# A change to a kernel

A Trainium2 kernel in raw Bass. Each change is traced through the code before it is run; then its result is given, and at the end why.

## The inputs

From the reference program:

~~~python
kernel_name = 'mk_decoder_postln_d4_seqx_r8_cb5e9e'
~~~

The reference program's inputs, by name, type and shape:

~~~text
x: float32 [32, 128, 128]
ctx_768: float32 [32, 77, 96]
mask_BxS_bf1: bool [32, 128]
mask_BxS2_bf1: bool [32, 77]
L0_attn_W_Q: float32 [32, 128, 32]
L0_attn_W_K: float32 [32, 128, 32]
L0_attn_W_V: float32 [256, 128, 1]
L0_attn_W_O: float32 [256, 1, 128]
L0_attn_b_Q: float32 [32, 32]
L0_attn_b_K: float32 [32, 32]
L0_attn_b_V: float32 [256, 1]
L0_attn_virtual_k: float32 [16, 32, 32]
L0_attn_virtual_v: float32 [16, 256, 1]
L0_xattn_Wq: float32 [128, 512]
L0_xattn_Wk: float32 [96, 512]
L0_xattn_Wv: float32 [96, 512]
L0_xattn_Wo: float32 [512, 128]
L0_xattn_bo: float32 [128]
L0_ffn_norm_scale: float32 [128]
L0_ffn_gate_w: float32 [128, 8]
L0_ffn_gate_b: float32 [8]
L0_ffn_mlp1_w: float32 [8, 128, 512]
L0_ffn_mlp1_b: float32 [8, 512]
L0_ffn_mlp2_w: float32 [8, 256, 128]
L0_ffn_mlp2_b: float32 [8, 128]
L1_attn_Wq: float32 [128, 128]
L1_attn_bq: float32 [128]
L1_attn_Wk: float32 [128, 128]
L1_attn_bk: float32 [128]
L1_attn_Wv: float32 [128, 128]
L1_attn_bv: float32 [128]
L1_attn_Wo: float32 [128, 128]
L1_attn_bo: float32 [128]
L1_xattn_w_q: float32 [128, 128]
L1_xattn_b_q: float32 [128]
L1_xattn_w_k: float32 [96, 128]
L1_xattn_b_k: float32 [128]
L1_xattn_w_v: float32 [96, 128]
L1_xattn_b_v: float32 [128]
L1_xattn_w_o: float32 [128, 128]
L1_xattn_b_o: float32 [128]
L1_ffn_router_w: float32 [128, 8]
L1_ffn_w1: float32 [8, 128, 128]
L1_ffn_w2: float32 [8, 128, 128]
L1_ffn_shared_gate_up: float32 [128, 256]
L1_ffn_shared_down: float32 [128, 128]
L1_ffn_shared_gate_w: float32 [128, 1]
L2_attn_Wq: float32 [128, 1024]
L2_attn_Wk: float32 [128, 1024]
L2_attn_Wv: float32 [128, 1024]
L2_attn_Wg: float32 [128, 1024]
L2_attn_bg: float32 [1024]
L2_attn_Wo: float32 [1024, 128]
L2_attn_ln1_w: float32 [128]
L2_attn_ln1_b: float32 [128]
L2_attn_ln2_w: float32 [128]
L2_attn_ln2_b: float32 [128]
L2_attn_W1: float32 [128, 512]
L2_attn_b1: float32 [512]
L2_attn_W2: float32 [512, 128]
L2_attn_b2: float32 [128]
L2_xattn_Wq: float32 [128, 128]
L2_xattn_Wk: float32 [96, 128]
L2_xattn_Wv: float32 [96, 128]
L2_xattn_W_film_in: float32 [128, 256]
L2_xattn_b_film_in: float32 [256]
L2_xattn_W_film_out: float32 [128, 256]
L2_xattn_b_film_out: float32 [256]
L2_xattn_g_norm_in: float32 [128]
L2_xattn_b_norm_in: float32 [128]
L2_xattn_g_norm_out: float32 [128]
L2_xattn_b_norm_out: float32 [128]
L2_xattn_g_ffn: float32 [128]
L2_xattn_b_ffn: float32 [128]
L2_xattn_W1: float32 [128, 512]
L2_xattn_b1: float32 [512]
L2_xattn_W2: float32 [512, 128]
L2_xattn_b2: float32 [128]
L2_xattn_log_dt: float32 [128]
L2_xattn_A_re: float32 [128, 64]
L2_xattn_A_im: float32 [128, 64]
L2_xattn_C_re: float32 [128, 64]
L2_xattn_C_im: float32 [128, 64]
L2_xattn_D_skip: float32 [128]
L2_xattn_mod_gate: float32 []
L2_ffn_Wg: float32 [128, 8]
L2_ffn_W1: float32 [8, 128, 512]
L2_ffn_b1: float32 [8, 512]
L2_ffn_W2: float32 [8, 512, 128]
L2_ffn_b2: float32 [8, 128]
L3_attn_Wq: float32 [128, 128]
L3_attn_bq: float32 [128]
L3_attn_Wk: float32 [128, 128]
L3_attn_bk: float32 [128]
L3_attn_Wv: float32 [128, 128]
L3_attn_bv: float32 [128]
L3_xattn_Wq: float32 [128, 128]
L3_xattn_bq: float32 [128]
L3_xattn_Wk: float32 [128, 96]
L3_xattn_bk: float32 [128]
L3_xattn_Wv: float32 [128, 96]
L3_xattn_bv: float32 [128]
L3_xattn_Wo: float32 [128, 128]
L3_xattn_bo: float32 [128]
L3_ffn_scale: float32 [128]
L3_ffn_centroids: float32 [8, 128]
L3_ffn_up_w: float32 [8, 128, 512]
L3_ffn_down_w: float32 [8, 256, 128]
~~~

## The kernel

This version passes the check below. Parts that the changes do not touch are left out, as marked.

~~~python
import math
from collections import namedtuple
from contextlib import ExitStack, contextmanager
import concourse.bass as bass
from concourse import mybir
ACT = mybir.ActivationFunctionType
ALU = mybir.AluOpType
AXX = mybir.AxisListType.X
F32 = mybir.dt.float32
U8 = mybir.dt.uint8
BF16 = mybir.dt.bfloat16
B_ALL = 32
P = 128
NB = 8
GB = 4
NG = NB // GB
GT = GB * P
L = 77
# ... lines 19 to 39 left out
def bc(ap, shape):
    return ap.broadcast_to(shape)
def pe_transpose4(nc, tiles, bank, ident):
    for j, t in enumerate(tiles):
        ins = nc.tensor.transpose(bank[:, j * P:(j + 1) * P], t, ident)
    return ins
def dve_ln_stats(nc, dve, E, s, k, src):
    st, mv = E.ln_stats[k % 8], E.ln_mv[k % 8]
    for b in range(GB):
        ins = nc.vector.bn_stats(st[:, b, :], src[:, b, :])
    ins.then_inc(s.ln_stats, 1)
    dve.wait_ge(s.ln_stats, k + 1)
    for b in range(GB):
        ins = nc.vector.bn_aggr(mv[:, b, :], st[:, b, :])
    ins.then_inc(s.ln_var, 1)
def dve_ln_apply(nc, dve, E, s, k, src, dst, scale=None, shift=None):
    mv, rstd = E.ln_mv[k % 8], E.ln_rstd[k % 8]
    dve.wait_ge(s.ln_std, k + 1)
    nc.vector.reciprocal(rstd[:], E.ln_std[k % 8][:]).then_inc(s.ln_rstd, 1)
    dve.wait_ge(s.ln_rstd, k + 1)
    for b in range(GB):
        ins = nc.vector.tensor_scalar(dst[:, b, :], src[:, b, :], mv[:, b, 0:1], rstd[:, b:b + 1],
                                      ALU.subtract, ALU.mult)
    if scale is not None:
        ins.then_inc(s.ln_core, 1)
        dve.wait_ge(s.ln_core, 2 * k + 1)
        ins = nc.vector.tensor_tensor(dst, dst, bc(scale.unsqueeze(1), [P, GB, P]), ALU.mult)
        ins.then_inc(s.ln_core, 1)
        dve.wait_ge(s.ln_core, 2 * k + 2)
        ins = nc.vector.tensor_tensor(dst, dst, bc(shift.unsqueeze(1), [P, GB, P]), ALU.add)
    return ins
def dve_layernorm(nc, dve, E, s, k, src, dst, scale=None, shift=None):
# ... lines 72 to 75 left out
def act_layernorm(nc, act, E, s, k):
    act.wait_ge(s.ln_var, k + 1)
    nc.scalar.activation(E.ln_std[k % 8][:], E.ln_mv[k % 8][:, :, 1], ACT.Sqrt,
                         bias=E.eps5[:]).then_inc(s.ln_std, 1)
# ... lines 80 to 85 left out
    mv, rstd = E.ln_mv[k % 8], E.ln_rstd[k % 8]
    dve.wait_ge(s.ln_rstd, k + 1)
    for b in range(GB):
        ins = nc.vector.tensor_scalar(dst[:, b, :], src[:, b, :], mv[:, b, 0:1], rstd[:, b:b + 1], ALU.subtract, ALU.mult)
# ... lines 90 to 97 left out
EXP_LN = "natural_log_exp_and_others"
LN = " ln_stats ln_var ln_std ln_rstd ln_core"
def grp(x, g):
    return x[:, g * GB:(g + 1) * GB, :]
def alloc_common(nc, ctx, E):
    def t(n, s, d=F32):
        return ctx.enter_context(nc.sbuf_tensor(n, s, d))
    E.x_all = t("x_res", [P, B_ALL, P]); E.ctx_all = t("ctx_T", [DC, B_ALL, L])
    E.vmask_all = t("vmask8", [P, B_ALL, L], U8); E.tmask_all = t("tmask8", [P, B_ALL], U8)
    E.act_warm = t("act_warm", [P, 1])
    E.ln_stats = [t(f"ln_stats{i}", [P, GB, 6]) for i in range(8)]
    E.ln_mv = [t(f"ln_mv{i}", [P, GB, 2]) for i in range(8)]
    E.ln_std = [t(f"ln_std{i}", [P, GB]) for i in range(8)]
    E.ln_rstd = [t(f"ln_rstd{i}", [P, GB]) for i in range(8)]
    E.ps = ctx.enter_context(nc.psum_tensor("banks", [P, 8, 512], F32))
    def scratch(c):
        return lambda n, s: c.enter_context(nc.sbuf_tensor(f"{n}_{nc.next_id()}", s, F32))
    E.scratch = scratch
def l0_attn(nc, E):
    W, PS = E.w, E.ps
    NB = B_ALL
    H, D, DV, VK = 32, 32, 8, 16
    K = P + VK
# ... lines 121 to 125 left out
    PB = 2
    NP = NB // PB
    PTOK = PB * P
# ... lines 129 to 132 left out
    FIRST = ["X", "K0", "Q0", "V", "K1", "Q1", "K2", "Q2", "K3", "Q3"]
    def due(n):
        return [(item, n // NPR + 1) for item in TAKE[n % NPR]] if n // NPR + 1 < NP else []
    with sublayer(nc, "cst vkc one xt_ps xt kq_ps raw flip0 flip1 cosm sinm rot v_ps v s_ps mx sub ex pt_ps pt z_ps shuf lnz rz zt o_ps res" + LN) as (s, ctx):
        sb = E.scratch(ctx)
        XT = sb("XT", [P, 2, PTOK])
        QT = sb("QT", [P, 2, NJ, PTOK]); KT = sb("KT", [P, 2, NJ, PB, K])
# ... lines 140 to 147 left out
        order = [(item, 0) for item in FIRST]
# ... lines 149 to 177 left out
        with nc.Block() as block:
# ... lines 179 to 279 left out
            def _(act):
                nc.scalar.preload_act_table_set(EXP_LN)
                def take(item, p):
                    if item == "V":
                        return
                    bank = ring(item, p)
                    if item == "X":
                        act.wait_ge(s.xt_ps, p + 1)
                        if p >= 2:
                            act.wait_ge(s.kq_ps, 8 * (p - 1))
                            act.wait_ge(s.v_ps, p - 1)
                        nc.scalar.copy(XT[:, p % 2, :], bank[:, 0:PTOK]).then_inc(s.xt, 1)
                        return
                    r, a = int(item[1]), int(item[0] == "Q")
                    q = NR * p + r
                    act.wait_ge(s.kq_ps, 2 * q + a + 1)
                    if q >= 2:
                        act.wait_ge(flips[q % 2], 128 * (q // 2))
                        act.wait_ge(s.cosm, 2 * (q - 1))
                    bias = W.bq if a else W.bk
                    for jj in range(2):
                        ins = nc.scalar.activation(RAW[:, q % 2, a, jj, :], bank[:, jj * PTOK:(jj + 1) * PTOK], ACT.Identity,
                                                   bias=bias[:, 2 * r + jj:2 * r + jj + 1])
                    ins.then_inc(s.raw, 1)
# ... lines 304 to 355 left out
            def _(dve):
# ... lines 357 to 367 left out
                def turn(q):
                    dve.wait_ge(flips[q % 2], 128 * (q // 2 + 1))
                    f = FL[:, q % 2].rearrange("p a j (b q) -> p (a j b) q", b=PB)
                    nc.vector.tensor_tensor(f, f, bc(E.sin.unsqueeze(1), [P, 8, P]), ALU.mult).then_inc(s.sinm, 1)
# ... lines 372 to 423 left out
def l0_xattn(nc, E, prefetch=()):
    W, PS = E.w, E.ps
# ... lines 426 to 431 left out
    with sublayer(nc, "xt_ps xt u_ps ua ud vz pz rb s_ps mx sub ex sm rz nm pt_ps pt zt_ps zt o_ps res w_ld" + LN) as (s, ctx):
        sb = E.scratch(ctx)
        QT = sb("QT", [P, NJ, NB * P]); KT = sb("KT", [P, NJ, NB, 2, L]); VA = sb("VA", [P, NB, H * D])
# ... lines 435 to 447 left out
        def done(eng, u):
# ... lines 449 to 602 left out
def moe(nc, E, kind, prefetch=(), store=None):
    W, PS = E.w, E.ps
    NB = B_ALL
    NG = NB // GB
    rms = kind in ("swiglu", "gated")
    NE = 8
# ... lines 609 to 641 stand in the diff
        m2 = sb("m2", [P, 2, PB]); ms = sb("ms", [P, 2, PB]); rstd = sb("rr", [P, 2, PB]); std = sb("sd", [P, 2, PB])
        RST = sb("RST", [P, 2, PB, 6]); RMV = sb("RMV", [P, 2, PB, 2])
        LG = sb("LG", [P, PB, 16]); M8 = sb("M8", [P, PB, 8]); RP = sb("RP", [P, PB, 16])
        XS = sb("XS", [P, PB, NE]); EX = sb("EX", [P, PB, NE]); SEL = sb("SEL", [P, PB, NE]); SX = sb("SX", [P, PB, NE])
        DEN = sb("DEN", [P, PB]); WT = sb("WT", [P, NB, NL]); WTT = sb("WTT", [NE, 2, GT])
        GATE = sb("GATE", [P, PB]) if shared else None; GL = sb("GL", [P, PB]) if shared else None
# ... lines 648 to 653 stand in the diff
            return PS[:, 6 + place[item] % 2, :]
        def side_free(pe, item):
            k = place[item] - 2
# ... lines 657 to 667 left out
            else:
                pe.wait_ge(s.accb, n + 1)
        with nc.Block() as block:
            @block.tensor
            def _(pe):
# ... lines 673 to 679 stand in the diff
                def logits(gp):
                    pe.wait_ge(s.xt, 2 * gp + 2)
                    side_free(pe, f"L{gp}")
                    for i in range(PB):
                        t = gp * PB + i
                        ins = nc.tensor.matmul(side(f"L{gp}")[:, i * NL:(i + 1) * NL], XT[:, t * P:(t + 1) * P], W.gw, start=True, stop=True)
                    ins.then_inc(s.lg_ps, 1)
                    if kind == "gated" and gp == 0:
                        pe.wait_ge(s.cn, 1)
                        side_free(pe, "C0")
                        nc.tensor.matmul(side("C0")[:, 0:NE], HALF[:], CN[:], start=True, stop=True).then_inc(s.cn_ps, 1)
                def up(u):
# ... lines 692 to 695 left out
                    for j in range(nblk[u]):
                        q = first[u] + j
                        if q >= 4:
                            p = q - 4
                            pu = max(i for i in range(U) if first[i] <= p)
# ... lines 701 to 705 left out
                            elif kind == "gated":
                                if pj % 2 == 0:
                                    pe.wait_ge(s.act_done, p // 2 + 1)
                                else:
                                    pe.wait_ge(s.dve_h, p // 2 + 1)
                            elif units[pu][0] < NE:
                                pe.wait_ge(s.act_done, pu + 1)
# ... lines 713 to 719 stand in the diff
                            w = W.w1[:, e, :]
                        elif kind == "gelu":
                            w = W.w1[:, e, j * P:(j + 1) * P]
                        elif kind == "swiglu":
                            w = W.w1[:, e, j % 2, (j // 2) * P:(j // 2 + 1) * P]
# ... lines 725 to 728 left out
                def down(u):
                    e, g = units[u]
                    if kind == "swiglu":
                        pe.wait_ge(s.gl2, 2 * u + 2)
                    elif kind == "gated":
                        pe.wait_ge(s.dve_h, 2 * u + 2)
                    elif kind == "gelu":
                        pe.wait_ge(s.act_done, 4 * u + 4)
                    elif e < NE:
                        pe.wait_ge(s.act_done, u + 1)
# ... lines 739 to 745 stand in the diff
                        w2 = [W.w2[:, e, j, :] for j in range(hb)]
                    for b in range(GB):
                        for j in range(len(w2)):
                            ins = nc.tensor.matmul(PS[:, 4 + u % 2, b * P:(b + 1) * P],
                                                   HT[:, u % 2, j, b * P:(b + 1) * P], w2[j],
                                                   start=j == 0, stop=j == len(w2) - 1)
                    ins.then_inc(s.y_ps, 1)
                def spread_weights(gp):
                    pe.wait_ge(s.wt, gp + 1)
                    for g in (2 * gp, 2 * gp + 1):
                        side_free(pe, f"W{g}")
                        for b in range(GB):
                            ins = nc.tensor.transpose(side(f"W{g}")[0:NE, b * P:(b + 1) * P], WT[:, g * GB + b, :], E.ident)
                        ins.then_inc(s.wtT_ps, 1)
                def bias(gp):
                    for g in (2 * gp, 2 * gp + 1):
                        pe.wait_ge(s.wtT, g + 1)
                        side_free(pe, f"B{g}")
                        for b in range(GB):
                            ins = nc.tensor.matmul(side(f"B{g}")[:, b * P:(b + 1) * P], WTT[:, g % 2, b * P:(b + 1) * P], W.b2, start=True, stop=True)
                        ins.then_inc(s.b2_ps, 1)
                turn(0)
                logits(0)
                up(0)
# ... lines 770 to 785 stand in the diff
                    sp.dma_start(dst, part).then_inc(s.w_ld, 16)
                if prefetch:
# ... lines 788 to 794 stand in the diff
            def _(act):
                def root(gp):
                    act.wait_ge(s.rm_ms, gp + 1)
# ... lines 798 to 815 stand in the diff
                        act.wait_ge(s.y_ps, u - 1)
                    if kind == "gelu":
                        for j in range(4):
                            act.wait_ge(s.h_ps, first[u] + j + 1)
                            ins = nc.scalar.activation(HT[:, u % 2, j, :], PS[:, (first[u] + j) % 4, :], ACT.Gelu,
                                                       bias=W.b1[:, e, j:j + 1]).then_inc(s.act_done, 1)
# ... lines 822 to 829 left out
                    elif kind == "gated":
                        for j in range(2):
                            k = 2 * u + j
                            act.wait_ge(s.h_ps, first[u] + 2 * j + 1)
                            if k >= 2:
                                act.wait_ge(s.dve_h, k - 1)
                            nc.scalar.activation(T1[:, k % 2, :], PS[:, (first[u] + 2 * j) % 4, :], ACT.Silu).then_inc(s.act_done, 1)
                    else:
                        for j in range(2):
                            k = 2 * u + j
                            act.wait_ge(s.glu, k + 1)
# ... lines 841 to 888 stand in the diff
                    dve.wait_ge(s.rm_var, gp + 1)
# ... lines 890 to 906 stand in the diff
                        nc.vector.tensor_tensor(LG[:, :, 0:NE], logits, bc(W.gb.unsqueeze(1), [P, PB, NE]), ALU.add).then_inc(s.lg, 1)
                    elif kind == "gated":
                        if gp == 0:
                            dve.wait_ge(s.cn_ps, 1)
                            nc.vector.tensor_copy(CNR[:], side("C0")[:, 0:NE]).then_inc(s.cn_row, 1)
                            dve.wait_ge(s.cn_row, 1)
                        nc.vector.tensor_tensor(LG[:, :, 0:NE], logits, bc(CNR[:].unsqueeze(1), [P, PB, NE]), ALU.add).then_inc(s.lg, 1)
                    else:
                        if shared:
                            nc.vector.tensor_copy(GL[:], logits[:, :, NE])
                        nc.vector.tensor_copy(LG[:, :, 0:NE], logits[:, :, 0:NE]).then_inc(s.lg, 1)
                    dve.wait_ge(s.lg, gp + 1)
                    for i in range(PB):
                        ins = nc.vector.max(M8[:, i, :], LG[:, i, 0:NE])
                    ins.then_inc(s.m8, 1)
# ... lines 922 to 927 stand in the diff
                        ins = nc.vector.match_replace(RP[:, i, :], M8[:, i, :], LG[:, i, :], 2 * NEG)
                    ins.then_inc(s.rep, 1)
                    dve.wait_ge(s.rep, gp + 1)
                    if kind == "gated":
# ... lines 932 to 948 stand in the diff
                        dve.wait_ge(s.y_ps, u - 1)
                    if kind == "gated":
                        for j in range(2):
                            k = 2 * u + j
                            dve.wait_ge(s.h_ps, first[u] + 2 * j + 2)
                            dve.wait_ge(s.act_done, k + 1)
# ... lines 955 to 980 left out
                def combine(u):
                    e, g = units[u]
                    dve.wait_ge(s.y_ps, u + 1)
                    if e == 0:
                        dve.wait_ge(s.wt, g // 2 + 1)
                        if double:
                            dve.wait_ge(s.two, g // 2 + 1)
                    for b in range(GB):
                        t = g * GB + b
                        ins = nc.vector.scalar_tensor_tensor(R[:, t, :], PS[:, 4 + u % 2, b * P:(b + 1) * P], WT[:, t, e:e + 1],
                                                             R[:, t, :], ALU.mult, ALU.add)
                    ins.then_inc(s.acc, 1)
                def add_bias(gp):
                    for g in (2 * gp, 2 * gp + 1):
                        dve.wait_ge(s.b2_ps, g + 1)
                        nc.vector.tensor_tensor(grp(R, g), grp(R, g), side(f"B{g}").rearrange("p (b d) -> p b d", b=GB), ALU.add).then_inc(s.accb, 1)
                def weight_rows(gp):
                    for g in (2 * gp, 2 * gp + 1):
                        dve.wait_ge(s.wtT_ps, g + 1)
                        nc.vector.tensor_copy(WTT[:, g % 2, :], side(f"W{g}")[0:NE, :]).then_inc(s.wtT, 1)
                nc.vector.memset(LG[:, :, NE:16], NEG)
                if kind == "gated":
                    nc.vector.memset(HALF[:], -0.5)
                    nc.vector.tensor_tensor(CN[:], W.gw, W.gw, ALU.mult).then_inc(s.cn, 1)
                if kind == "swiglu":
                    nc.vector.tensor_copy(b1p[:], W.b1[:, :, 0, :])
# ... lines 1007 to 1051 stand in the diff
def l3_ffn(nc, E, **kw): moe(nc, E, "gated", **kw)
def l1_attn(nc, E):
    W, PS = E.w, E.ps
    H, D = 16, 8
    with sublayer(nc, "xt_ps xt qk_ps v_ps neg pos ex q v kv_ps kvm ks kvd n_ps den rz zn zt_ps zt o_ps rb res" + LN) as (s, ctx):
        sb = E.scratch(ctx)
        NEGP = sb("NEG", [P, 2 * NG, GT]); Q = sb("Q", [P, 2 * NG, GT])
        V = sb("V", [P, NB, P + 1])
# ... lines 1060 to 1179 left out
def xattn16(nc, E, prefetch=()):
    W, PS = E.w, E.ps
    NB = B_ALL
    NG = NB // GB
# ... lines 1184 to 1188 left out
    with sublayer(nc, "xt_ps xt k_ps k kd v_ps v one q_ps q s_ps mx sub ex pt_ps pt z_ps rz zt o_ps rb res w_ld" + LN) as (s, ctx):
        sb = E.scratch(ctx)
        XT = sb("XT", [P, 2, GT]); QT = sb("QT", [P, 2, GT]); KT = sb("KT", [P, 2, GB, L]); KD = sb("KD", [P, 2, GB, 4, L])
# ... lines 1192 to 1196 left out
        order = [("X", 0), ("K", 0), ("V", 0), ("Q", 0)]
# ... lines 1198 to 1255 left out
                        ins = nc.tensor.transpose(bank_of("T", k)[0:L, c * P:(c + 1) * P], SM[:, t % 3, 4 * c + a, :], E.ident)
# ... lines 1257 to 1405 left out
    W, PS = E.w, E.ps
    NG = B_ALL // GB
# ... lines 1408 to 1424 left out
        sb = E.scratch(ctx)
# ... lines 1426 to 1728 left out
def ffn(nc, E, post_norm=False, coming=()):
    W, PS = E.w, E.ps
    NH = 4
    with sublayer(nc, "xn xt_ps xt h_ps hid y_ps xr res po pr c_ld" + LN) as (s, ctx):
        sb = E.scratch(ctx)
# ... lines 1734 to 1800 left out
def l2_tail(nc, E, A, M, u_dram, fo_dram):
    PS = E.ps
    NG = B_ALL // GB
# ... lines 1804 to 1808 left out
    units = []
# ... lines 1810 to 1819 left out
    with sublayer(nc, "st_a var_a ln_a rs_a nm_a xn st_o var_o ln_o rs_o nm_o ex_ st_i var_i ln_i rs_i nm_i xi "
                      "prep mb tm tx xt hid h_ps y_ps rx0 rx res te xe k_ps k v_ps v q_ps q s_ps sc m8 wk sub ex nx den rden wh aw a_ps at "
                      "c_ps ct f_ps fc fb u1 u2 aff su0 su1 sf0 sf1") as (s, ctx):
        sb = E.scratch(ctx)
# ... lines 1824 to 1830 left out
        U = sb("U", [P, 2, GB, P]); F = sb("F", [P, 2, GB, 4 * P])
# ... lines 1832 to 1837 left out
        R = E.r_all
# ... lines 1839 to 1861 left out
        with nc.Block() as block:
# ... lines 1863 to 1924 left out
                def turn(g):
                    o = begin("TX", g)
                    pe.wait_ge(s.xn, g + 1)
                    pe_transpose4(nc, [XN[:, b, :] for b in range(GB)], o, E.ident).then_inc(s.tx, 1)
# ... lines 1929 to 1950 left out
                def root(kind, g):
                    c, _, var, lnv, rs, _ = ln[kind]
                    act.wait_ge(var, g + 1)
                    nc.scalar.activation(LV[:, c, g % 2], MV[:, c, g % 2, :, 1], ACT.Ln, bias=E.eps5[:]).then_inc(lnv, 1)
                    act.wait_ge(lnv, g + 1)
                    nc.scalar.activation(RS[:, c, g % 2], LV[:, c, g % 2], ACT.Exp, scale=-0.5).then_inc(rs, 1)
# ... lines 1957 to 2068 left out
            def _(dve):
                def stats(kind, g, src):
                    c, st, var, _, _, nm = ln[kind]
# ... lines 2072 to 2096 left out
                def weigh(g):
                    o = g % 2
                    dve.wait_ge(s.ex, g + 1)
                    nc.vector.scalar_tensor_tensor(EX[:, o], WK[:], GONE, EX[:, o], ALU.is_equal, ALU.mult).then_inc(s.nx, 1)
                    dve.wait_ge(s.nx, g + 1)
                    nc.vector.tensor_reduce(DEN[:, o], EX[:, o], AXX, ALU.add).then_inc(s.den, 1)
                    dve.wait_ge(s.den, g + 1)
                    nc.vector.reciprocal(DEN[:, o], DEN[:, o]).then_inc(s.rden, 1)
                    dve.wait_ge(s.rden, g + 1)
                    if g >= 2:
                        dve.wait_ge(s.aw, g - 1)
                    nc.vector.tensor_tensor(WH[:, o], DEN[:, o], bc(TM[:, g * GB:(g + 1) * GB].unsqueeze(1), [P, H, GB]), ALU.mult).then_inc(s.wh, 1)
# ... lines 2109 to 2151 left out
def s4d_kernel(nc, E, k_dram, prefetch=()):
    W = E.w
# ... lines 2154 to 2157 left out
        sb = E.scratch(ctx)
# ... lines 2159 to 2276 left out
def s4d_conv(nc, E, k_dram, u_dram, y_dram, prefetch):
    PS = E.ps
    DCH = 16
    NCH = P // DCH
    with sublayer(nc, "u_ld t_ld0 t_ld1 ur_ps ur y_ps y y_st w_ld") as (s, ctx):
        sb = E.scratch(ctx)
        U = sb("U", [P, B_ALL, P]); Y = sb("Y", [P, B_ALL, P]); T = sb("T", [P, 2, DCH, P]); UR = sb("UR", [P, B_ALL, P])
# ... lines 2284 to 2321 left out
def l2_xattn_out(nc, E, half, coming=()):
# ... lines 2323 to 2331 left out
    ffn(nc, E, post_norm=True, coming=coming)
def l3_attn(nc, E):
    W = E.w
    PS = E.ps
    with sublayer(nc, "xt_ps xt qk_ps qk v_ps v s_ps mx sub ex pt_ps pt z_ps rz zn res" + LN) as (s, ctx):
        sb = E.scratch(ctx)
        QT = sb("QT", [P, 2, GT]); KT = sb("KT", [P, 2, GT]); VA = sb("VA", [P, 2, GB, P + 1])
# ... lines 2339 to 2437 left out
        E = Environment()
        E.weights = {}
# ... lines 2440 to 2482 left out
        E.ident, E.ones_row, E.eps5, E.eps6, E.one = c["ident"], c["ones_row"], c["eps5"], c["eps6"], c["one"]
        E.ln2_20, E.headmask, E.flip, E.mask4 = c["ln2_20"], c["headmask"], c["flip"], c["mask4"]
        c, later = consts(top, "a_")
        E.blockmask = c["blockmask"]
        E.gla_sum, E.gla_after, E.gla_upto, E.gla_tril = c["gla_sum"], c["gla_after"], c["gla_upto"], c["gla_tril"]
# ... lines 2488 to 2533 left out
        E.r_all = region[:, RESID:RESID + B_ALL * P].rearrange("p (b d) -> p b d", b=B_ALL)
# ... lines 2535 to 2547 left out
def layout(i):
    import numpy as np
    col = lambda v: v.reshape(-1, 1)
    row = lambda v: v.reshape(1, -1)
    rep = lambda v: np.broadcast_to(v.reshape(1, -1), (P, v.size))
    split = lambda w: w.reshape(w.shape[0] // P, P, w.shape[1]).transpose(1, 0, 2)
    esplit = lambda w: w.reshape(w.shape[0], w.shape[1] // P, P, w.shape[2]).transpose(2, 0, 1, 3)
    d = {}
    def put(layer, **arrays):
        for k, a in arrays.items():
            d[f"{layer}__{k}"] = a
# ... lines 2559 to 2572 left out
    wo[:, :, 0] = g("W_O")[:, 0, :][perm].reshape(4, 8, 8, P)
    put("l0_attn", **l0, wv=g("W_V")[:, :, 0].T[:, perm], bv=rep(g("b_V").reshape(-1)[perm]), wo=wo.reshape(4, P, P).transpose(1, 0, 2),
        vk=vk.reshape(P, 8, 16), vv=vv.reshape(P, 4, P))
# ... lines 2576 to 2582 stand in the diff
    put("l1_attn", wq=g("Wq").T, wk=g("Wk").T, wv=g("Wv").T, wo=g("Wo").T, bq=col(g("bq")), bk=row(g("bk")), bv=rep(g("bv")), bo=rep(g("bo")))
    g = lambda n: i["L1_xattn_" + n]
    put("l1_xattn", wq=g("w_q"), wk=g("w_k"), wv=g("w_v"), wo=g("w_o"), bq=col(g("b_q")), bk=col(g("b_k")), bv=rep(g("b_v")), bo=rep(g("b_o")))
    g = lambda n: i["L1_ffn_" + n]
    put("l1_ffn", gw=np.concatenate([g("router_w"), g("shared_gate_w")], 1), w1=g("w1").transpose(1, 0, 2), w2=g("w2").transpose(1, 0, 2),
# ... lines 2588 to 2601 left out
    put("l2_ffn", gw=g("Wg"), w1=g("W1").transpose(1, 0, 2), b1=g("b1").reshape(8, 4, P).transpose(2, 0, 1), w2=esplit(g("W2")), b2=g("b2"))
    g = lambda n: i["L3_attn_" + n]
    put("l3_attn", wq=g("Wq").T, wk=g("Wk").T, wv=g("Wv").T, bq=col(g("bq")), bk=col(g("bk")), bv=rep(g("bv")))
# ... lines 2605 to 2611 stand in the diff
    d["tmask"] = i["mask_BxS_bf1"].view(np.uint8).T
    return {k: np.ascontiguousarray(a) for k, a in d.items()} | shape_constants()
def shape_constants():
# ... lines 2615 to 2651 left out
~~~

## The check

Each version is built for the chip and then run in the instruction-level simulator with its race detector on. The run must end, and the outputs must be finite and agree with the reference within bounds. A version can fail by a data race, a semaphore race, a deadlock, NaN or inf, wrong values, a read of memory that it has not written, or a refusal by the build. The simulator fills memory that was never written with NaN and refuses most reads of bytes that still belong to an earlier tile.

## Change 1, to the kernel above

~~~diff
--- before.py
+++ after.py
@@ -609,33 +609,37 @@
     blocks = {"swiglu": 4, "silu": 1, "gelu": 4, "gated": 4}[kind]
     hb = {"swiglu": 2, "silu": 1, "gelu": 4, "gated": 2}[kind]
     shared = kind == "silu"
-    units = [(e, g) for e in range(NE) for g in range(NG)]
-    if shared:
-        units += [(NE, g) for g in range(NG)]
-    U = len(units)
     NL = NE + 1 if shared else NE
     NPAIR = NG // 2
+    S = 2 * NL
+    units = [(e, 2 * gp + i) for gp in range(NPAIR) for e in range(NL) for i in range(2)]
+    U = len(units)
     PB = 2 * GB
     nblk = [2 if (shared and e == NE) else blocks for e, g in units]
     first = [sum(nblk[:u]) for u in range(U)]
     eps = {"swiglu": E.eps5, "gated": E.eps6}.get(kind)
     double = kind in ("swiglu", "gated")
     has_b2 = kind in ("swiglu", "gelu")
+    spill = kind == "swiglu"
     R = E.x
+    def slot(u):
+        gp, k = divmod(u, S)
+        return k, gp - 1 if gp else None, gp if gp < NPAIR else None, gp + 1 if gp + 1 < NPAIR else None
     order = ["T0", "T1", "L0"] + (["C0"] if kind == "gated" else [])
-    for u in range(1, 2 * NPAIR + 2):
-        if u % 2 == 1 and u // 2 + 1 < NPAIR:
-            order += [f"T{u + 1}", f"T{u + 2}"]
-        if has_b2 and u % 2 == 1 and u >= 3:
-            order += [f"B{u - 3}", f"B{u - 2}"]
-        if u % 2 == 1 and u // 2 + 1 < NPAIR:
-            order += [f"L{u // 2 + 1}"]
-        if has_b2 and u % 2 == 0:
-            order += [f"W{u - 2}", f"W{u - 1}"]
+    for u in range(1, U):
+        k, _, here, coming = slot(u)
+        if has_b2 and k == 5:
+            order += [f"W{2 * here}", f"W{2 * here + 1}"]
+        if has_b2 and k == 7:
+            order += [f"B{2 * here}", f"B{2 * here + 1}"]
+        if k == 9 and coming is not None:
+            order += [f"T{2 * coming}", f"T{2 * coming + 1}"]
+        if k == 11 and coming is not None:
+            order += [f"L{coming}"]
     place = {item: k for k, item in enumerate(order)}
     with sublayer(nc, "rm_stats rm_var rm_m2 rm_ms rm_std rm_rstd tn two xt_ps xt cn cn_ps cn_row lg_ps lg lgz m8 m8m rep sel sub ex "
                       "selx den rden wt wt_ps wtT_ps wtT b2_ps accb b1 "
-                      "xo w_ld st h_ps act_done dve_h glu sig gs gl2 y_ps acc" + LN) as (s, ctx):
+                      "xo xo2 w_ld st h_ps act_done dve_h glu sig gs gl2 y_ps yw acc badd f_st rm_var2 f_var f_ln f_rs f_nm gate1 gate2") as (s, ctx):
         sb = E.scratch(ctx)
         XT = sb("XT", [P, NB * P])
         TN = sb("TN", [P, 2, PB, P]) if rms else None
@@ -648,6 +652,9 @@
         HT = sb("HT", [P, 2, hb, GT])
         T1 = sb("T1", [P, 2, GT]); T2 = sb("T2", [P, 2, GT]); T3 = sb("T3", [P, 2, GT])
         CN = sb("CN", [P, NE]); CNR = sb("CNR", [P, NE]); HALF = sb("HALF", [P, P]) if kind == "gated" else None
+        FST = sb("FST", [P, PB, 6]); FMV = sb("FMV", [P, PB, 2]); FLV = sb("FLV", [P, PB]); FRS = sb("FRS", [P, PB]); FNM = sb("FNM", [P, PB])
+        T4 = sb("T4", [P, 2, GT]) if spill else None
+        BB = sb("BB", [P, 2, GT]) if spill else None
         b1p = sb("b1p", [P, NE, 2]) if kind == "swiglu" else None
         b1lin = sb("b1l", [P, NE, 2]) if kind == "swiglu" else None
         def side(item):
@@ -673,7 +680,7 @@
                 def turn(gp):
                     for g in (2 * gp, 2 * gp + 1):
                         if rms:
-                            pe.wait_ge(s.tn, gp + 1)
+                            pe.wait_ge(s.tn, g + 1)
                         side_free(pe, f"T{g}")
                         src = [TN[:, gp % 2, (g % 2) * GB + b, :] for b in range(GB)] if rms else [E.x[:, g * GB + b, :] for b in range(GB)]
                         pe_transpose4(nc, src, side(f"T{g}"), E.ident).then_inc(s.xt_ps, 1)
@@ -713,7 +720,7 @@
                             elif pj == 0:
                                 pe.wait_ge(s.act_done, pu + 1)
                             else:
-                                pe.wait_ge(s.dve_h, pu - NE * NG + 1)
+                                pe.wait_ge(s.dve_h, units[pu][1] + 1)
                         if shared and e == NE:
                             w = W.sgu[:, j * P:(j + 1) * P]
                         elif kind == "silu":
@@ -739,7 +746,7 @@
                     else:
                         pe.wait_ge(s.dve_h, g + 1)
                     if u >= 2:
-                        pe.wait_ge(s.acc, u - 1)
+                        pe.wait_ge(s.yw if spill else s.acc, u - 1)
                     if kind == "silu":
                         w2 = [W.sd[:] if e == NE else W.w2[:, e, :]]
                     else:
@@ -770,16 +777,16 @@
                 for u in range(1, U + 1):
                     if u < U:
                         up(u)
-                    ahead = u // 2 + 1
-                    if u % 2 == 1 and ahead < NPAIR:
-                        turn(ahead)
-                    if has_b2 and u % 2 == 1 and 3 <= u <= 2 * NPAIR + 1:
-                        bias((u - 3) // 2)
+                    k, _, here, coming = slot(u)
+                    if has_b2 and k == 5:
+                        spread_weights(here)
+                    if has_b2 and k == 7:
+                        bias(here)
                     down(u - 1)
-                    if u % 2 == 1 and ahead < NPAIR:
-                        logits(ahead)
-                    if has_b2 and u % 2 == 0 and u <= 2 * NPAIR:
-                        spread_weights(u // 2 - 1)
+                    if k == 9 and coming is not None:
+                        turn(coming)
+                    if k == 11 and coming is not None:
+                        logits(coming)
             @block.sync
             def _(sp):
                 for dst, part in prefetch:
@@ -788,7 +795,10 @@
                     sp.wait_ge(s.w_ld, 16 * len(prefetch))
                 if store is not None:
                     for g in range(NG):
-                        sp.wait_ge(s.xo, g + 1)
+                        if g < NG - 1:
+                            sp.wait_ge(s.xo, g + 1)
+                        else:
+                            sp.wait_ge(s.xo2, 1)
                         sp.dma_start(store[:, g * GB:(g + 1) * GB], grp(E.x, g)).then_inc(s.st, 16)
                     sp.wait_ge(s.st, 16 * NG)
             @block.scalar
@@ -798,18 +808,61 @@
                     nc.scalar.activation(std[:, gp % 2], ms[:, gp % 2], ACT.Ln, bias=eps[:]).then_inc(s.rm_std, 1)
                     act.wait_ge(s.rm_std, gp + 1)
                     nc.scalar.activation(rstd[:, gp % 2], std[:, gp % 2], ACT.Exp, scale=-0.5).then_inc(s.rm_rstd, 1)
+                def scale_rows(g):
+                    o = (g // 2) % 2
+                    act.wait_ge(s.rm_rstd, g // 2 + 1)
+                    if g >= 4:
+                        act.wait_ge(s.xt_ps, g - 3)
+                    for b in range(GB):
+                        i = (g % 2) * GB + b
+                        ins = nc.scalar.activation(TN[:, o, i, :], E.x[:, g * GB + b, :], ACT.Identity, scale=rstd[:, o, i:i + 1])
+                    ins.then_inc(s.tn, 1)
                 def take(gp):
                     for g in (2 * gp, 2 * gp + 1):
                         act.wait_ge(s.xt_ps, g + 1)
-                        nc.scalar.copy(XT[:, g * GT:(g + 1) * GT], side(f"T{g}")).then_inc(s.xt, 1)
+                        if rms:
+                            nc.scalar.activation(XT[:, g * GT:(g + 1) * GT], side(f"T{g}"), ACT.Identity, scale=W.scale).then_inc(s.xt, 1)
+                        else:
+                            nc.scalar.copy(XT[:, g * GT:(g + 1) * GT], side(f"T{g}")).then_inc(s.xt, 1)
                 def soften(gp):
                     act.wait_ge(s.sub, gp + 1)
                     nc.scalar.activation(EX[:], XS[:], ACT.Exp).then_inc(s.ex, 1)
                     if shared:
-                        nc.scalar.activation(GATE[:], GL[:], ACT.Sigmoid).then_inc(s.ex, 1)
+                        nc.scalar.activation(GATE[:], GL[:], ACT.Exp, scale=-1.0).then_inc(s.ex, 1)
+                def final_root(gp):
+                    act.wait_ge(s.f_var, gp + 1)
+                    nc.scalar.activation(FLV[:], FMV[:, :, 1], ACT.Ln, bias=E.eps5[:]).then_inc(s.f_ln, 1)
+                    act.wait_ge(s.f_ln, gp + 1)
+                    nc.scalar.activation(FRS[:], FLV[:], ACT.Exp, scale=-0.5).then_inc(s.f_rs, 1)
+                def final_apply(g):
+                    act.wait_ge(s.f_nm, g // 2 + 1)
+                    for b in range(GB):
+                        i = (g % 2) * GB + b
+                        x = E.x[:, g * GB + b, :]
+                        ins = nc.scalar.activation(x, x, ACT.Identity, bias=FNM[:, i:i + 1], scale=FRS[:, i:i + 1])
+                    ins.then_inc(s.xo, 1)
+                def weigh(u):
+                    e, g = units[u]
+                    act.wait_ge(s.y_ps, u + 1)
+                    if e == 0:
+                        act.wait_ge(s.wt, g // 2 + 1)
+                    if u >= 2:
+                        act.wait_ge(s.acc, u - 1)
+                    for b in range(GB):
+                        ins = nc.scalar.activation(T4[:, u % 2, b * P:(b + 1) * P], PS[:, 4 + u % 2, b * P:(b + 1) * P], ACT.Identity,
+                                                   scale=WT[:, g * GB + b, e:e + 1])
+                    ins.then_inc(s.yw, 1)
+                def save_bias(gp):
+                    for g in (2 * gp, 2 * gp + 1):
+                        act.wait_ge(s.b2_ps, g + 1)
+                        if g >= 2:
+                            act.wait_ge(s.badd, g - 1)
+                        nc.scalar.copy(BB[:, g % 2, :], side(f"B{g}")).then_inc(s.accb, 1)
+                nc.scalar.preload_act_table_set(EXP_LN)
                 if rms:
-                    nc.scalar.preload_act_table_set(EXP_LN)
                     root(0)
+                    for g in range(2):
+                        scale_rows(g)
                 take(0)
                 for u, (e, g) in enumerate(units):
                     if u >= 2 and kind in ("gelu", "silu"):
@@ -841,48 +894,91 @@
                             if k >= 2:
                                 act.wait_ge(s.gs, k - 1)
                             nc.scalar.activation(T2[:, k % 2, :], T1[:, k % 2, :], ACT.Sigmoid, scale=1.702).then_inc(s.sig, 1)
-                    if u % 2 == 0 and u // 2 < NPAIR:
-                        if kind != "silu" and (kind != "gated" or u // 2 + 1 < NPAIR):
-                            nc.scalar.preload_act_table_set(EXP_LN)
-                        if kind != "gated":
-                            soften(u // 2)
-                        if rms and u // 2 + 1 < NPAIR:
-                            root(u // 2 + 1)
-                    if u % 2 == 0 and u // 2 + 1 < NPAIR:
-                        take(u // 2 + 1)
-                    last = u - (U - NG)
-                    if last == NG // 2 + 1:
-                        for n in range(NG // 2):
-                            act_layernorm(nc, act, E, s, n)
-                for n in range(NG // 2, NG):
-                    act_layernorm(nc, act, E, s, n)
+                    if spill and u:
+                        weigh(u - 1)
+                    k, done, here, coming = slot(u)
+                    if u == 0 and kind != "gated":
+                        nc.scalar.preload_act_table_set(EXP_LN)
+                        soften(0)
+                    if k == 5:
+                        nc.scalar.preload_act_table_set(EXP_LN)
+                        if rms and coming is not None:
+                            root(coming)
+                            scale_rows(2 * coming)
+                        if done is not None:
+                            final_root(done)
+                    if k == 6 and rms and coming is not None:
+                        scale_rows(2 * coming + 1)
+                    if k == 8 and spill:
+                        save_bias(here)
+                    if k == 10 and coming is not None:
+                        take(coming)
+                    if k in (10, 11) and done is not None:
+                        final_apply(2 * done + k - 10)
+                    if k == 13 and kind != "gated" and coming is not None:
+                        nc.scalar.preload_act_table_set(EXP_LN)
+                        soften(coming)
+                if spill:
+                    weigh(U - 1)
+                nc.scalar.preload_act_table_set(EXP_LN)
+                final_root(NPAIR - 1)
+                final_apply(NG - 2)
             @block.gpsimd
             def _(pool):
                 def twice(gp):
-                    pool.wait_ge(s.tn, gp + 1)
+                    pool.wait_ge(s.tn, 2 * gp + 2)
                     x = E.x[:, gp * PB:(gp + 1) * PB, :]
                     nc.gpsimd.tensor_tensor(x, x, x, ALU.add).then_inc(s.two, 1)
+                def centre(gp):
+                    pool.wait_ge(s.f_rs, gp + 1)
+                    nc.gpsimd.tensor_tensor(FNM[:], FNM[:], FRS[:], ALU.mult).then_inc(s.f_nm, 1)
+                def add_rows(u):
+                    e, g = units[u]
+                    pool.wait_ge(s.yw, u + 1)
+                    if e == 0:
+                        pool.wait_ge(s.two, g // 2 + 1)
+                    elif u >= 2:
+                        pool.wait_ge(s.acc, u - 1)
+                    if has_b2 and u % S in (10, 11):
+                        pool.wait_ge(s.badd, g + 1)
+                    x = grp(R, g)
+                    nc.gpsimd.tensor_tensor(x, x, T4[:, u % 2, :].rearrange("p (b d) -> p b d", b=GB), ALU.add).then_inc(s.acc, 1)
+                def add_saved(gp):
+                    for g in (2 * gp, 2 * gp + 1):
+                        pool.wait_ge(s.accb, g + 1)
+                        x = grp(R, g)
+                        nc.gpsimd.tensor_tensor(x, x, BB[:, g % 2, :].rearrange("p (b d) -> p b d", b=GB), ALU.add).then_inc(s.badd, 1)
                 if double:
                     twice(0)
-                if kind == "swiglu":
-                    for u, (e, g) in enumerate(units):
+                for u in range(U):
+                    k, done, here, coming = slot(u)
+                    if spill:
                         for j in range(2):
-                            k = 2 * u + j
-                            pool.wait_ge(s.sig, k + 1)
-                            nc.gpsimd.tensor_tensor(T1[:, k % 2, :], T1[:, k % 2, :], T2[:, k % 2, :], ALU.mult).then_inc(s.gs, 1)
-                        if u % 2 == 0 and u // 2 + 1 < NPAIR:
-                            twice(u // 2 + 1)
-                elif double:
-                    for gp in range(1, NPAIR):
-                        twice(gp)
+                            q = 2 * u + j
+                            pool.wait_ge(s.sig, q + 1)
+                            nc.gpsimd.tensor_tensor(T1[:, q % 2, :], T1[:, q % 2, :], T2[:, q % 2, :], ALU.mult).then_inc(s.gs, 1)
+                        if u:
+                            add_rows(u - 1)
+                    if k == 6 and done is not None:
+                        centre(done)
+                    if k == 9 and spill:
+                        pool.wait_ge(s.acc, u)
+                        add_saved(here)
+                    if k == 11 and double and coming is not None:
+                        twice(coming)
+                if spill:
+                    add_rows(U - 1)
+                centre(NPAIR - 1)
             @block.vector
             def _(dve):
-                def rms_norm(gp):
+                def rms_stats(gp, half):
                     o = gp % 2
-                    for i in range(PB):
+                    for i in range(half * GB, half * GB + GB):
                         ins = nc.vector.bn_stats(RST[:, o, i, :], E.x[:, gp * PB + i, :])
                     ins.then_inc(s.rm_stats, 1)
-                    dve.wait_ge(s.rm_stats, gp + 1)
+                def rms_sum(gp):
+                    o = gp % 2
+                    dve.wait_ge(s.rm_stats, 2 * gp + 2)
                     for i in range(PB):
                         ins = nc.vector.bn_aggr(RMV[:, o, i, :], RST[:, o, i, :])
                     ins.then_inc(s.rm_var, 1)
@@ -890,17 +986,25 @@
                     nc.vector.tensor_tensor(m2[:, o], RMV[:, o, :, 0], RMV[:, o, :, 0], ALU.mult).then_inc(s.rm_m2, 1)
                     dve.wait_ge(s.rm_m2, gp + 1)
                     nc.vector.tensor_tensor(ms[:, o], m2[:, o], RMV[:, o, :, 1], ALU.add).then_inc(s.rm_ms, 1)
-                def rms_apply(gp):
-                    o = gp % 2
-                    dve.wait_ge(s.rm_rstd, gp + 1)
-                    if gp >= 2:
-                        dve.wait_ge(s.xt_ps, 2 * gp - 2)
+                def final_stats(g):
+                    if spill:
+                        dve.wait_ge(s.acc, (g // 2 + 1) * S - 1 + g % 2)
+                        dve.wait_ge(s.badd, g + 1)
+                    if g % 2 == 0 and g:
+                        dve.wait_ge(s.f_rs, g // 2)
+                    for b in range(GB):
+                        ins = nc.vector.bn_stats(FST[:, (g % 2) * GB + b, :], R[:, g * GB + b, :])
+                    ins.then_inc(s.f_st, 1)
+                def final_sum(gp):
+                    dve.wait_ge(s.f_st, 2 * gp + 2)
+                    if gp:
+                        dve.wait_ge(s.xo, 2 * gp)
                     for i in range(PB):
-                        ins = nc.vector.scalar_tensor_tensor(TN[:, o, i, :], E.x[:, gp * PB + i, :], rstd[:, o, i:i + 1], W.scale,
-                                                             ALU.mult, ALU.mult)
-                    ins.then_inc(s.tn, 1)
-                def route(gp):
-                    wt = WT[:, gp * PB:(gp + 1) * PB, :]
+                        ins = nc.vector.bn_aggr(FMV[:, i, :], FST[:, i, :])
+                    ins.then_inc(s.rm_var2, 1)
+                    dve.wait_ge(s.rm_var2, gp + 1)
+                    nc.vector.tensor_scalar(FNM[:], FMV[:, :, 0], -1.0, None, ALU.mult).then_inc(s.f_var, 1)
+                def pick(gp):
                     dve.wait_ge(s.lg_ps, gp + 1)
                     logits = side(f"L{gp}")[:, 0:PB * NL].rearrange("p (t e) -> p t e", e=NL)
                     if kind == "swiglu":
@@ -922,6 +1026,8 @@
                     dve.wait_ge(s.m8, gp + 1)
                     if kind != "gated":
                         nc.vector.tensor_tensor(XS[:], LG[:, :, 0:NE], bc(M8[:, :, 0:1], [P, PB, NE]), ALU.subtract).then_inc(s.sub, 1)
+                def mark(gp):
+                    wt = WT[:, gp * PB:(gp + 1) * PB, :]
                     nc.vector.memset(M8[:, :, (1 if kind == "gated" else 2):8], NEG).then_inc(s.m8m, 1)
                     dve.wait_ge(s.m8m, gp + 1)
                     for i in range(PB):
@@ -932,17 +1038,26 @@
                         nc.vector.tensor_tensor(wt[:, :, 0:NE], RP[:, :, 0:NE], LG[:, :, 0:NE], ALU.not_equal).then_inc(s.wt, 1)
                     else:
                         nc.vector.tensor_tensor(SEL[:], RP[:, :, 0:NE], LG[:, :, 0:NE], ALU.not_equal).then_inc(s.sel, 1)
-                        dve.wait_ge(s.sel, gp + 1)
-                        dve.wait_ge(s.ex, (2 if shared else 1) * (gp + 1))
-                        nc.vector.tensor_tensor(SX[:], EX[:], SEL[:], ALU.mult).then_inc(s.selx, 1)
-                        dve.wait_ge(s.selx, gp + 1)
-                        nc.vector.tensor_reduce(DEN[:], SX[:] if kind == "swiglu" else EX[:], AXX, ALU.add).then_inc(s.den, 1)
-                        dve.wait_ge(s.den, gp + 1)
-                        nc.vector.reciprocal(DEN[:], DEN[:]).then_inc(s.rden, 1)
-                        dve.wait_ge(s.rden, gp + 1)
-                        if shared:
-                            nc.vector.tensor_copy(wt[:, :, NE], GATE[:])
-                        nc.vector.tensor_tensor(wt[:, :, 0:NE], SX[:], bc(DEN[:].unsqueeze(2), [P, PB, NE]), ALU.mult).then_inc(s.wt, 1)
+                def share(gp):
+                    wt = WT[:, gp * PB:(gp + 1) * PB, :]
+                    if kind == "gated":
+                        return
+                    dve.wait_ge(s.sel, gp + 1)
+                    dve.wait_ge(s.ex, (2 if shared else 1) * (gp + 1))
+                    nc.vector.tensor_tensor(SX[:], EX[:], SEL[:], ALU.mult).then_inc(s.selx, 1)
+                    if shared:
+                        nc.vector.tensor_scalar(GATE[:], GATE[:], 1.0, None, ALU.add).then_inc(s.gate1, 1)
+                    dve.wait_ge(s.selx, gp + 1)
+                    nc.vector.tensor_reduce(DEN[:], SX[:] if kind == "swiglu" else EX[:], AXX, ALU.add).then_inc(s.den, 1)
+                    if shared:
+                        dve.wait_ge(s.gate1, gp + 1)
+                        nc.vector.reciprocal(wt[:, :, NE], GATE[:]).then_inc(s.gate2, 1)
+                    dve.wait_ge(s.den, gp + 1)
+                    nc.vector.reciprocal(DEN[:], DEN[:]).then_inc(s.rden, 1)
+                    dve.wait_ge(s.rden, gp + 1)
+                    if shared:
+                        dve.wait_ge(s.gate2, gp + 1)
+                    nc.vector.tensor_tensor(wt[:, :, 0:NE], SX[:], bc(DEN[:].unsqueeze(2), [P, PB, NE]), ALU.mult).then_inc(s.wt, 1)
                 def hidden(u):
                     e, g = units[u]
                     if u >= 2 and kind in ("gated", "swiglu"):
@@ -1007,45 +1122,57 @@
                     nc.vector.tensor_scalar(b1lin[:], W.b1[:, :, 1, :], 1.0, None, ALU.add).then_inc(s.b1, 1)
                     dve.wait_ge(s.b1, 1)
                 if rms:
-                    rms_norm(0)
-                    rms_apply(0)
+                    for half in range(2):
+                        rms_stats(0, half)
+                    rms_sum(0)
                 hidden(0)
-                if kind == "swiglu":
+                if spill:
                     gate(0)
-                if rms:
-                    rms_norm(1)
-                route(0)
-                if rms:
-                    rms_apply(1)
+                pick(0)
+                mark(0)
+                share(0)
                 for u in range(1, U + 1):
                     if u < U:
                         hidden(u)
-                    if u >= 2:
-                        dve.wait_ge(s.acc, u - 1)
-                    combine(u - 1)
-                    if kind == "swiglu" and u < U:
+                    if not spill:
+                        if u >= 3:
+                            dve.wait_ge(s.acc, u - 2)
+                        combine(u - 1)
+                    k, done, here, coming = slot(u)
+                    if rms and coming is not None and k in (1, 2):
+                        rms_stats(coming, k - 1)
+                    if rms and coming is not None and k == 3:
+                        rms_sum(coming)
+                    if done is not None and here is not None and k in (2, 3):
+                        if not spill:
+                            dve.wait_ge(s.acc, done * S + S)
+                        final_stats(2 * done + k - 2)
+                    if done is not None and here is not None and k == 4:
+                        final_sum(done)
+                    if has_b2 and k == 6:
+                        weight_rows(here)
+                    if has_b2 and not spill and k == 8:
+                        dve.wait_ge(s.acc, u)
+                        add_bias(here)
+                        dve.wait_ge(s.accb, 2 * here + 2)
+                    if coming is not None and k == 12:
+                        pick(coming)
+                    if coming is not None and k == 13:
+                        mark(coming)
+                    if coming is not None and k == 14:
+                        share(coming)
+                    if spill and u < U:
                         gate(u)
-                    if u % 2 == 0 and u // 2 < NPAIR:
-                        if rms and u // 2 + 1 < NPAIR:
-                            rms_norm(u // 2 + 1)
-                        route(u // 2)
-                        if rms and u // 2 + 1 < NPAIR:
-                            rms_apply(u // 2 + 1)
-                    if has_b2 and u % 2 == 0 and u <= 2 * NPAIR:
-                        weight_rows(u // 2 - 1)
-                    if has_b2 and u % 2 == 1 and 3 <= u <= 2 * NPAIR + 1:
-                        dve.wait_ge(s.acc, u)
-                        add_bias((u - 3) // 2)
-                        dve.wait_ge(s.accb, u - 1)
-                    last = u - 1 - (U - NG)
-                    if last >= 0:
-                        dve.wait_ge(s.acc, u)
-                        dve_ln_stats(nc, dve, E, s, last, grp(R, last))
-                    if last >= NG // 2 + 1 and last < NG - 1 + 1:
-                        n = last - NG // 2 - 1
-                        dve_ln_apply(nc, dve, E, s, n, grp(R, n), grp(E.x, n)).then_inc(s.xo, 1)
-                for n in range(NG // 2 - 1, NG):
-                    dve_ln_apply(nc, dve, E, s, n, grp(R, n), grp(E.x, n)).then_inc(s.xo, 1)
+                if not spill:
+                    dve.wait_ge(s.acc, U)
+                for g in (NG - 2, NG - 1):
+                    final_stats(g)
+                final_sum(NPAIR - 1)
+                dve.wait_ge(s.f_rs, NPAIR)
+                for b in range(GB):
+                    x = E.x[:, (NG - 1) * GB + b, :]
+                    ins = nc.vector.tensor_scalar(x, x, FMV[:, GB + b, 0:1], FRS[:, GB + b:GB + b + 1], ALU.subtract, ALU.mult)
+                ins.then_inc(s.xo2, 1)
 def l0_ffn(nc, E, **kw): moe(nc, E, "swiglu", **kw)
 def l1_ffn(nc, E, **kw): moe(nc, E, "silu", **kw)
 def l2_ffn(nc, E, **kw): moe(nc, E, "gelu", **kw)
@@ -2576,7 +2703,7 @@
     g = lambda n: i["L0_xattn_" + n]
     put("l0_xattn", wq=g("Wq"), wk=g("Wk"), wv=g("Wv"), wo=split(g("Wo")), bo=rep(g("bo")))
     g = lambda n: i["L0_ffn_" + n]
-    put("l0_ffn", scale=rep(g("norm_scale")), gw=g("gate_w"), gb=rep(g("gate_b")),
+    put("l0_ffn", scale=col(g("norm_scale")), gw=g("gate_w"), gb=rep(g("gate_b")),
         w1=g("mlp1_w").reshape(8, P, 256, 2).transpose(1, 0, 3, 2), b1=g("mlp1_b").reshape(8, 2, P, 2).transpose(2, 0, 3, 1),
         w2=esplit(g("mlp2_w")), b2=g("mlp2_b"))
     g = lambda n: i["L1_attn_" + n]
@@ -2605,7 +2732,7 @@
     g = lambda n: i["L3_xattn_" + n]
     put("l3_xattn", wq=g("Wq").T, wk=g("Wk").T, wv=g("Wv").T, wo=g("Wo").T, bq=col(g("bq")), bk=col(g("bk")), bv=rep(g("bv")), bo=rep(g("bo")))
     g = lambda n: i["L3_ffn_" + n]
-    put("l3_ffn", scale=rep(g("scale")), gw=g("centroids").T, w1=g("up_w").transpose(1, 0, 2), w2=esplit(g("down_w")))
+    put("l3_ffn", scale=col(g("scale")), gw=g("centroids").T, w1=g("up_w").transpose(1, 0, 2), w2=esplit(g("down_w")))
     d["x"] = i["x"].transpose(1, 0, 2)
     d["ctxT"] = i["ctx_768"].transpose(2, 0, 1)
     d["vmask"] = np.broadcast_to(i["mask_BxS2_bf1"].view(np.uint8)[None], (P, B_ALL, L))
~~~

### Trace

1. Hunks in order.
- Header: units become pair-major. `S = 2 * NL` is 16, or 18 for silu, and U is 64 or 72. The side-bank `order` is rebuilt, `spill` is swiglu, and the semaphore list changes.
- Tiles: FST, FMV, FLV, FRS, FNM, plus T4 and BB for swiglu.
- PE: `turn` waits `tn` at g+1, the shared `dve_h` index changes, `down` waits `yw` under spill, and the side work moves to k = 5, 7, 9, 11.
- SP: the store waits `xo` for g < 7 and `xo2` for g = 7.
- ACT: adds scale_rows, a scaling take, an exp gate, final_root, final_apply, weigh and save_bias.
- Pool: adds centre, add_rows and add_saved; twice moves.
- DVE: RMS statistics are split, final statistics are added, route becomes pick/mark/share, and the loop is new.
- Layout: both norm scales become columns.

2. Side banks 6 and 7. PE issues T0, T1, L0 (and C0), then W at k=5, B at k=7, T at k=9 and L at k=11. `order` appends in that same sequence. For swiglu: T0, T1, L0, W0, W1, B0, B1, T2, T3, L1. B0 follows W0 in its bank. T2 follows B0, so it needs the printed `pe.wait_ge(s.accb, n + 1)`, met by ACT's save_bias at k=8, or by DVE's add_bias for gelu. The other branches of side_free are left out. At u=U, slot gives k=0 with here and coming None, so nothing is indexed past the end.

3. Could the side work deadlock? PE k=5 needs `wt`, from share at k=14 of the previous pair. Share needs `ex` from ACT k=13, which needs `sub` from DVE k=12, which needs logits from PE k=11. Those need `xt` from ACT k=10, then the transposes of PE k=9, then `tn` from ACT k=5 and 6, then `rm_ms` from DVE k=3. Each step is at an earlier k. DVE hidden(u) precedes its side work and feeds ACT's sigmoids, so no cycle closes.

4. RMS path. `ACT.Identity, scale=rstd[:, o, i:i + 1]` scales token rows. After the transpose, partitions are features, so `scale=W.scale` from `col(...)` is a legal [P,1] operand. TN reuse at g=4 waits `xt_ps` 1, the transpose of g=0. twice(gp) waits `tn` 2gp+2, so both halves of E.x have been read before doubling. The algebra and the order hold.

5. Shared gate. ACT writes exp(-GL); DVE adds 1 after `ex` reaches 2(gp+1), waits `gate1`, and takes the reciprocal into column NE. The final weight instruction waits `gate2` before raising `wt`. This is the sigmoid, and all 9 columns are written before combine reads them. Shared dve_h: pairs run in g order, so unit (8,g) raises the count to g+1, matching `units[pu][1] + 1`.

6. Non-spill accumulation. combine(n) waits acc n-1, i.e. combine(n-2), which is the previous write to the same group: groups alternate, for example u=2 is (1,0) after u=0 is (0,0). At k=8 `dve.wait_ge(s.acc, u)` covers combine(7); the `accb` wait after add_bias covers the next combine. The weaker acc wait closes here.

7. Final norm. For done=0, final_stats waits acc S, or S-1 and S under spill, plus badd. final_sum writes FMV and the negative mean. ACT computes FRS, Pool multiplies FNM by FRS, and ACT applies. final_sum(gp) waits xo 2gp, so FNM and FRS are free. FST reuse waits f_rs g//2. xo reaches 6 in the loop and 7 from `final_apply(NG - 2)`; the store asks for at most 7. Group 7 waits f_rs 4 on DVE and raises xo2 once. The counts close.

8. Swiglu PSUM and T4. down(u) waits yw u-1, so weigh(u-2) has finished with bank 4+u%2. weigh(u) waits acc u-1, so add_rows(u-2) has read T4[u%2]. weigh waits y_ps u+1, and wt for e=0. No bank or T4 overlap. BB: save_bias(g=2) waits badd 1, so BB slot 0 has been read.

9. Pool read-modify-write of R in pair 0. add_rows(8), issued at loop index 9, is group 0 and brings acc to 9. Then `if k == 9 and spill:` waits acc 9 and runs add_saved(0): group 0 raises badd to 1, group 1 raises it to 2. Both write R. Prior additions to both groups are covered.

10. The next write at loop index 10: two `gs` products for unit 10, then add_rows(9). Unit 9 is (e=4, i=1), so g=1. Its waits are `yw` 10 and `pool.wait_ge(s.acc, u - 1)`, which is acc 8. The badd guard is `if has_b2 and u % S in (10, 11):`; inside add_rows u is 9, so it is skipped. Does anything else order add_saved's write of group 1 before this read of group 1?

11. Trace of yw 10. weigh(9) waits y_ps 10 and acc 8. down(9) waits gl2 20 from DVE gate(9), which rests on the `gs` products of unit 9. Those were issued at Pool index 9 before add_saved. Pool's sig 21 and 22 waits rest on ACT work needing at most glu and `gs` of unit 9. ACT's `accb` precedes add_saved. No wait reaches badd 2. Only Pool program order remains between a write and a read of the same R bytes.

12. Does program order suffice? The Trainium skill's GPSIMD page says completion does not hold back the next Pool instruction, while each core finishes its own share of N before starting N+1. Both operands use the same partitions per core, so the stated stale-read hazard between different cores does not directly apply, and silicon values may come out right. The check, however, runs a race detector, and this kernel orders same-engine dependencies by semaphore throughout: `pool.wait_ge(s.acc, u)` before add_saved, `acc` u-1 across intervening products, and `two` for Pool's own doubling. Under that discipline add_rows(9) is missing badd. Unit 10 (group 0) and unit 11 (group 1) have the guard; unit 9 is the first toucher of group 1. The same gap recurs at units 25, 41 and 57.

13. Space: T4 and BB add 4096 bytes each, with about 0.4 KiB of statistics. The layer total cannot be formed from the printed lines, so no refusal follows.

14. Weighing. Deadlock, counts, algebra and PSUM reuse close. The one open access is the group 1 read in add_rows(9) after add_saved, in the first swiglu layer, with no semaphore on any schedule. The forecast is a data race on R there. The remaining doubt is whether the detector accepts Pool's own program order.

Verdict before the run: it fails with a data race (chance of passing: 35 in 100).

### Result

The version failed with a data race.

~~~text
RaceCondition: Single-core race (core 0)
READ(x_res) without proper synchronization with prior op WRITE(x_res) which is Pool instruction #358, but this READ is only synchronized with Pool instructions through #356.
Prior Instruction I-16149 :  PL TensorTensor wait:S[accb_13738]>=2 out=[dt.float32@x_res_set+512:[[4096, 128], [1, 512]]] in=[dt.float32@x_res_set+512:[[4096, 128], [1, 512]], dt.float32@BB_13793_set+512:[[1024, 128], [1, 512]]] op=AluOpType.add  update:S[badd_13754]++1
Current Instruction I-16156 :  PL TensorTensor wait:S[acc_13753]>=8 out=[dt.float32@x_res_set+512:[[4096, 128], [1, 512]]] in=[dt.float32@x_res_set+512:[[4096, 128], [1, 512]], dt.float32@T4_13792_set+512:[[1024, 128], [1, 512]]] op=AluOpType.add  update:S[acc_13753]++1
~~~

## Trying a fix

Step 10 found it: the prior instruction (`accb` 2, `BB`, writer #358) is group 1's `add_saved`; the current one (`acc` 8, `T4`) is `add_rows(9)`, synchronized through #356 only. It must wait `badd` 2, so residue 9 belongs in the guard, which covers units 25, 41 and 57 too.

~~~diff
--- before.py
+++ after.py
@@ -940,5 +940,5 @@
                     elif u >= 2:
                         pool.wait_ge(s.acc, u - 1)
-                    if has_b2 and u % S in (10, 11):
+                    if has_b2 and u % S in (9, 10, 11):
                         pool.wait_ge(s.badd, g + 1)
                     x = grp(R, g)
~~~

Unit 9 now waits `badd` 2, raised by group 1's `add_saved`; units 25, 41 and 57 wait 4, 6 and 8. Every awaited increment is issued earlier on Pool and depends only on earlier work, so no deadlock or new count appears. Space is unchanged. What remains is that the first report stopped the run, so later pairs, the final norm or the other layers may hide a second fault; their printed waits close, which makes a pass more likely. Chance of passing: 77 in 100.

The patched version passed the check.

The passing run confirms that the `badd` wait at unit 9 removes the report and that no later fault fails the check; the patched version was not run on a chip. The patch cures the fault. The entry for residue 9 does the work: once unit 9 has waited for `badd` 2, the inherited waits of units 10 and 11 add nothing. It gives up only the start of `add_rows(9)` ahead of the completion of `add_saved(0)`, and the same at units 25, 41 and 57.

## Why change 1 failed

The rule that decides the case comes from the message: a Pool read must be synchronized with the earlier Pool write, and Pool queue order does not count.

Before the change both additions to R, in `combine` and in `add_bias`, were DVE's. `add_bias` was followed by `dve.wait_ge(s.accb, u - 1)`, so the next `combine` could not start before both groups had been written.

On a chip (not run) only the checker should object. Both operands start at the same partition, and the GPSIMD page has each core finish its share of N before N+1; its stale read concerns a different core's partitions.

The trace in hindsight. The forecast of a data race was right. Step 10 decided it, by finding that unit 9 waits `acc` 8 while the guard names 10 and 11. Step 11 has one false reading: it says sig 21 and 22 rest on work "needing at most glu and `gs` of unit 9". For unit 10, k is 20 and 21, so `act.wait_ge(s.glu, k + 1)` asks for 21 and 22, which belong to unit 10. Only the `gs` waits, 19 and 20, are unit 9's. Its conclusion stands, since the missing order is confirmed. The result settles the doubt in step 14: the detector does not accept Pool program order. Steps 2, 3 and 11, and the statement in the try that no deadlock appears, leaned partly on left-out lines of `side_free`, `gate` and `hidden`. The patched version's pass agrees with the trace's view that the other waits close.

To carry over. When a side addition is slipped between the alternating read-modify-writes of two groups on one Pool queue, compute the unit that next touches each group from the issue index, since `add_rows(u - 1)` lags the loop by one, and check that a wait before that unit, its own or an earlier one on the same queue, covers the side addition.
